# A change to a kernel

A Trainium2 kernel in raw Bass. Each change is traced through the code before it is run; then its result is given, and at the end why.

## The inputs

From the reference program:

~~~python
kernel_name = 'mk_decoder_preln_d1_seqx_r8_6cd3f8'
~~~

The reference program's inputs, by name, type and shape:

~~~text
x: float32 [8, 128, 256]
ctx_2048: float32 [8, 128, 256]
L0_attn_Wq: float32 [256, 256]
L0_attn_bq: float32 [256]
L0_attn_Wk: float32 [256, 64]
L0_attn_bk: float32 [64]
L0_attn_Wv: float32 [256, 64]
L0_attn_bv: float32 [64]
L0_attn_Wo: float32 [256, 256]
L0_attn_bo: float32 [256]
L0_ffn_gate_w: float32 [16, 256]
L0_ffn_sgate_w: float32 [1, 256]
L0_ffn_w13: float32 [16, 352, 256]
L0_ffn_w2: float32 [16, 256, 176]
L0_ffn_shared_gate_up_w: float32 [1408, 256]
L0_ffn_shared_down_w: float32 [256, 704]
~~~

## The kernel

This version passes the check below. Parts that the changes do not touch are left out, as marked.

~~~python
from contextlib import ExitStack
import numpy as np
import concourse.bass as bass
from concourse import mybir
F32 = mybir.dt.float32
F32R = mybir.dt.float32r
BF16 = mybir.dt.bfloat16
U32 = mybir.dt.uint32
U16 = mybir.dt.uint16
ALU = mybir.AluOpType
ACT = mybir.ActivationFunctionType
AX = mybir.AxisListType
B, T, D = 8, 128, 256
NH, DH, NG = 16, 16, 4
PAD = 32
BLK = 4
ROWT = 4
KC = D // 128
QKV = NH * DH + 2 * NG * DH
ROT = NH * DH + NG * DH
TOPK = 4
NE, HE, HS = 16, 176, 704
HID = NE * HE + HS
NC = -(-HID // 128)
RING = 4
PARTS = 3
NCO = NE + 1
HALF = 512
NHALF = B * T // HALF
HB = B // NHALF
WROW = KC * 256 + D
SCALE = DH ** -0.5
EPS = 1e-5
MASKED = -1e30
WARM = (11, 2, 10, 3)
def decoder_layer(nc, x_in, ctx_in, wqkv_in, bqkv_in, wo_in, bo_in, rope_in, masks_in, gate_in,
                  chunks_in, select_in, ident_in, iota_in, out):
    ctx = ExitStack()
    with ctx:
        def sb(name, shape, dt=F32):
            return ctx.enter_context(nc.sbuf_tensor(name, shape, dt))
        def bank(name, dt=F32):
            return ctx.enter_context(nc.psum_tensor(name, [128, 2048 // mybir.dt.size(dt)], dt))
        def sem(name):
            return ctx.enter_context(nc.semaphore(name))
        ident = sb("ident", [128, 128])
        ident_b = sb("ident_b", [128, 128], BF16)
        masks = sb("masks", [128, 2, BLK * 128], BF16)
        rope = sb("rope", [128, 2, ROT])
        wqkv = sb("wqkv", [128, KC, QKV])
        bqkv = sb("bqkv", [128, QKV])
        wo = sb("wo", [128, KC, D])
        bo = sb("bo", [128, D])
        gate = sb("gate", [128, KC, NCO + 1])
        gate_h = sb("gate_h", [128, KC, NCO + 1], F32R)
        gate_l = sb("gate_l", [128, KC, NCO + 1], F32R)
        iota = sb("iota", [128, NE])
        expo = sb("expo", [128, B])
        euler = sb("euler", [128, 1])
        zero_b = sb("zero_b", [1, HALF], BF16)
        x = sb("x", [128, B + 1, D])
        ctx_sb = sb("ctx_sb", [128, B, D])
        x2 = sb("x2", [128, B, D])
        x3 = sb("x3", [128, B, D])
        stat1 = sb("stat1", [128, B, 6])
        mv1 = sb("mv1", [128, B + 1, 2])
        ve1 = sb("ve1", [128, B])
        rstd1 = sb("rstd1", [128, B + 1])
        xth = sb("xth", [128, KC, B * T], F32R)
        xtl = sb("xtl", [128, KC, B * T], F32R)
        xn1 = sb("xn1", [128, D])
        xt1 = sb("xt1", [128, KC, 128])
        qkv = sb("qkv", [128, QKV])
        turned = sb("turned", [128, ROT])
        swapped = sb("swapped", [128, ROT])
        q_pad = sb("q_pad", [128, BLK, ROWT, PAD])
        k_pad = sb("k_pad", [128, NG, PAD])
        v_pad = sb("v_pad", [128, NG, PAD])
# ... lines 79 to 100 left out
        logits_t = sb("logits_t", [NCO + 1, B * T])
        logits = sb("logits", [128, B, NCO])
        top_l = sb("top_l", [128, B])
        ex = sb("ex", [128, B, NE])
        ex_g = sb("ex_g", [128, B])
        ex_g1 = sb("ex_g1", [128, B])
        ex_sum = sb("ex_sum", [128, B])
# ... lines 108 to 110 left out
        top_f = sb("top_f", [128, B, 8])
        picked = sb("picked", [128, TOPK, B, NE])
        coef = sb("coef", [128, B, NCO])
        coef_r = sb("coef_r", [128, 2, B, NCO])
# ... lines 115 to 119 left out
        sel = sb("sel", [PARTS * NCO, RING, 128], BF16)
        silu = sb("silu", [128, 2, HALF])
        gu = sb("gu", [128, 2, HALF])
        hid = sb("hid", [128, 2, HALF])
        hid_h = sb("hid_h", [128, 2, HALF], F32R)
        hid_l = sb("hid_l", [128, 2, HALF], F32R)
        y_t = sb("y_t", [128, KC, HALF])
        y = sb("y", [128, NHALF * 2, 2, D])
        pb = [bank(f"bank{i}") for i in range(8)]
        ps_s = [pb[g][:, :] for g in range(ROWT)]
        ps_x, ps_q, ps_o, ps_w = pb[4], pb[5], pb[6], pb[7]
        ps_g, ps_u, ps_c, ps_y, ps_t = [pb[0], pb[1]], [pb[2], pb[3]], pb[4], [pb[5], pb[6]], pb[7]
# ... lines 132 to 140 left out
        zeros_ready = sem("zeros_ready")
        pads_ready = sem("pads_ready")
        ident_b_ready = sem("ident_b_ready")
        gate_h_ready = sem("gate_h_ready")
# ... lines 145 to 194 left out
        route = sem("route")
        shifted_ready = sem("shifted_ready")
        exps_ready = sem("exps_ready")
        coef_ready = sem("coef_ready")
        coef_psum = sem("coef_psum")
# ... lines 200 to 216 left out
        SELF, CROSS = 0, 1
        def store(sp, half, pair):
            m = 2 * half + pair
            sp.wait_ge(y_ready, m + 1)
            b = m * 2
            sp.dma_start(out[b:b + 2].rearrange("b p d -> p b d"), y[:, m, :, :]).then_inc(y_stored, 16)
        @block.sync
        def _(sp):
# ... lines 225 to 231 left out
            def load_chunk(n, c, r):
                if not isinstance(n, int) or n >= RING:
                    sp.wait_ge(wl_ready, n - RING + 1)
                    sp.wait_ge(co_psum, n - RING + 1)
                sp.dma_start(w_raw[:, r, :], chunks_in[bass.ds(c, 1)].rearrange("c p n -> p (c n)")).then_inc(w_loaded[r], 16)
                sp.dma_start(sel[:, r, :].bitcast(U16), select_in[bass.ds(c, 1)].rearrange("c p n -> p (c n)")).then_inc(w_loaded[r], 16)
            for half in range(NHALF):
                for r in range(RING):
                    load_chunk(half * NC + r, r, r)
                with sp.Fori(1, NC // RING) as turn:
                    for r in range(RING):
                        load_chunk(turn * RING + (half * NC + r), turn * RING + r, r)
            for half in range(NHALF):
                for pair in range(2):
                    store(sp, half, pair)
            sp.wait_ge(y_stored, 16 * NHALF * 2)
        @block.gpsimd
        def _(pool):
            pool.memset(zero_b[:, :], 0.0).then_inc(zeros_ready, 1)
            pool.memset(q_pad[:, :, :, :], 0.0).then_inc(pads_ready, 1)
            pool.memset(k_pad[:, :, :], 0.0).then_inc(pads_ready, 1)
            pool.memset(v_pad[:, :, :], 1.0).then_inc(pads_ready, 1)
            pool.memset(expo[:, :], -0.5).then_inc(pads_ready, 1)
            pool.memset(euler[:, :], float(np.e)).then_inc(pads_ready, 1)
            pool.memset(rstd1[:, B:B + 1], 0.0).then_inc(pads_ready, 1)
            pool.memset(mv1[:, B:B + 1, :], 0.0).then_inc(pads_ready, 1)
            pool.memset(qc_pad[:, :, :, :], 0.0).then_inc(pads_ready, 1)
            pool.memset(c_pad[:, :, :, :], 1.0).then_inc(pads_ready, 1)
            pool.memset(x[:, B, :], 0.0).then_inc(pads_ready, 1)
            pool.wait_ge(pads_ready, 10)
            pool.wait_ge(var1_ready, 1)
            pool.tensor_tensor(rstd1[:, 0:2], ve1[:, 0:2], expo[:, 0:2], ALU.pow).then_inc(rstd1_ready, 1)
            pool.wait_ge(ident_loaded, 16)
            pool.tensor_copy(ident_b[:, :], ident[:, :]).then_inc(ident_b_ready, 1)
            pool.wait_ge(var1_ready, 2)
            pool.tensor_tensor(rstd1[:, 2:B], ve1[:, 2:B], expo[:, 2:B], ALU.pow).then_inc(rstd1_ready, 1)
            pool.wait_ge(x_first, 16)
            pool.wait_ge(x_rest, 16)
            pool.wait_ge(wo_loaded, 32)
            for b in range(B):
                ins = pool.tensor_tensor(x2[:, b, :], x[:, b, :], bo[:, :], ALU.add)
            ins.then_inc(xb_ready, 1)
            pool.wait_ge(ctx_loaded, 16)
            def inverse_deviation(kind, b):
                pool.wait_ge(ve_ready[kind], b + 1)
                pool.tensor_tensor(rstd2[:, kind:kind + 1], ve2[:, kind:kind + 1], expo[:, 0:1], ALU.pow
                                   ).then_inc(rstd_ready[kind], 1)
            def pad_context(c):
                if not isinstance(c, int) or c:
                    pool.wait_ge(values_psum[CROSS], 2 * c)
                pool.tensor_copy(c_pad[:, :, :, 0:DH],
                                 ctx_sb[:, bass.ds(c, 1), :].rearrange("p b (j g d) -> p (b j) g d", j=BLK, g=ROWT)
                                 ).then_inc(c_pad_ready, 1)
            def iteration(t, cross_on, tail_on):
                if cross_on:
                    pad_context(t - 1)
                if tail_on:
                    inverse_deviation(CROSS, t - 2)
                inverse_deviation(SELF, t)
            iteration(0, False, False)
            iteration(1, True, False)
            with pool.Fori(2, B) as t:
                iteration(t, True, True)
            pad_context(B - 1)
            inverse_deviation(CROSS, B - 2)
            def low_part(n, r):
                pool.wait_ge(wh_ready, n + 1)
                pool.tensor_tensor(w_l[:, r, :], w_raw[:, r, :], w_h[:, r, :].bitcast(F32), ALU.subtract
                                   ).then_inc(wl_ready, 1)
            def route_exps(half):
                bs = slice(half * HB, (half + 1) * HB)
                pool.wait_ge(shifted_ready, 2 * half + 2)
                pool.tensor_tensor(ex[:, bs, :], euler[:, :].unsqueeze(2).broadcast_to([128, HB, NE]), ex[:, bs, :],
                                   ALU.pow).then_inc(exps_ready, 1)
                pool.tensor_tensor(ex_g[:, bs], euler[:, :].broadcast_to([128, HB]), ex_g[:, bs],
                                   ALU.pow).then_inc(exps_ready, 1)
            low_part(0, 0)
            route_exps(0)
            low_part(1, 1)
            inverse_deviation(CROSS, B - 1)
            low_part(2, 2)
            low_part(3, 3)
            for r in range(RING):
                low_part(RING + r, r)
                if r == 0:
                    route_exps(1)
            with pool.Fori(2 * RING, NHALF * NC, RING) as n:
                for r in range(RING):
                    low_part(n + r, r)
        @block.scalar
        def _(act):
            act.dma_start(ident[:, :], ident_in).then_inc(ident_loaded, 16)
            act.dma_start(bqkv[:, :], bqkv_in.partition_broadcast(128)).then_inc(rope_loaded, 16)
            act.dma_start(masks[:, :, :].bitcast(U16), masks_in).then_inc(masks_loaded, 16)
            act.dma_start(bo[:, :], bo_in.partition_broadcast(128)).then_inc(wo_loaded, 16)
            act.dma_start(wo[:, :, :], wo_in.rearrange("(k p) n -> p k n", p=128)).then_inc(wo_loaded, 16)
            def front_a(f):
                act.wait_ge(xt1_psum, f + 1)
                act.activation(xt1[:, :, :], ps_w[:, 0:KC * 128].rearrange("p (k n) -> p k n", k=KC), ACT.Copy
                               ).then_inc(xt1_ready, 1)
            def front_c(f):
                act.wait_ge(qkt_psum, f + 1)
                act.activation(qt[:, :, :], ps_q[:, :].rearrange("p (j n) -> p j n", j=BLK), ACT.Copy, scale=SCALE
                               ).then_inc(qt_ready, 1)
            def cross_q(c):
                act.wait_ge(qc_psum, c + 1)
                act.activation(qtc[:, :, :], ps_q[:, :].rearrange("p (j n) -> p j n", j=BLK), ACT.Copy, scale=SCALE
                               ).then_inc(qtc_ready, 1)
            def exps(kind, b, u):
                for g in (2 * u, 2 * u + 1):
                    act.wait_ge(max_ready[kind], 4 * b + g + 1)
                    for j in range(BLK):
                        ins = act.activation(probs[:, g, j, :], ps_s[g][:, 128 * j:128 * j + 128], ACT.Exp,
                                             bias=neg_max[:, g, j:j + 1])
                    ins.then_inc(probs_ready[kind], 1)
            def take_probs_t(kind, b, g):
                act.wait_ge(probs_t_psum[kind], 4 * b + g + 1)
                act.activation(probs_t[:, g, :, :], ps_s[g].rearrange("p (j n) -> p j n", j=BLK), ACT.Copy
                               ).then_inc(probs_t_ready[kind][g // 2], 1)
            def take_values(b):
                act.wait_ge(values_psum[CROSS], 2 * b + 2)
                act.activation(values_tc[:, :, :], ps_o[:, :].rearrange("p (j n) -> p j n", j=BLK), ACT.Copy
                               ).then_inc(values_taken[CROSS], 1)
            def take_attn_t(b):
                act.wait_ge(attn_t_psum, b + 1)
                act.activation(attn_t[:, :, :], ps_x[:, 0:KC * 128].rearrange("p (k n) -> p k n", k=KC), ACT.Copy
                               ).then_inc(attn_t_ready, 1)
            def take_xth(b, source):
                act.wait_ge(xt3_psum, b + 1)
                act.activation(xth[:, :, bass.ds(b * T, T)],
                               source[:, 0:KC * 128].rearrange("p (k n) -> p k n", k=KC), ACT.Copy
                               ).then_inc(xth_ready, 1)
            def take_logits_t(half):
                act.wait_ge(lt_psum, half + 1)
                act.activation(logits_t[:, half * HALF:(half + 1) * HALF], ps_w[0:NCO + 1, :], ACT.Copy
                               ).then_inc(lt_ready, 1)
            def take_coefs(half):
                act.wait_ge(coef_psum, half + 1)
                act.activation(coef_t[:, half * HALF:(half + 1) * HALF], ps_w[0:PARTS * NCO, :].bitcast(BF16)[:, 0:HALF],
                               ACT.Copy).then_inc(coef_t_ready, 1)
            def iteration(t, cross_on, tail_on):
                if tail_on:
                    take_values(t - 2)
                exps(SELF, t, 0)
                front_a(t + 1)
                exps(SELF, t, 1)
                if cross_on:
                    cross_q(t - 1)
                take_probs_t(SELF, t, 2)
                if tail_on:
                    take_xth(t - 2, ps_x)
                if cross_on:
                    exps(CROSS, t - 1, 0)
                    exps(CROSS, t - 1, 1)
                take_attn_t(t)
# ... lines 387 to 389 left out
            front_a(0)
            front_c(0)
            iteration(0, False, False)
            iteration(1, True, False)
            with act.Fori(2, B) as t:
                iteration(t, True, True)
            def high_part(n, r, m):
                act.wait_ge(w_loaded[r], 32 * (m + 1))
                if not isinstance(n, int) or n >= RING:
                    act.wait_ge(down_done, n - RING + 1)
                act.activation(w_h[:, r, :], w_raw[:, r, :], ACT.Copy).then_inc(wh_ready, 1)
            high_part(0, 0, 0)
            take_values(B - 2)
            take_logits_t(0)
            cross_q(B - 1)
            high_part(1, 1, 0)
            take_xth(B - 2, ps_x)
            exps(CROSS, B - 1, 0)
            exps(CROSS, B - 1, 1)
            take_probs_t(CROSS, B - 1, 1)
            take_probs_t(CROSS, B - 1, 2)
            take_values(B - 1)
            take_coefs(0)
            def chunk(n, k, q, ahead=True):
                if ahead:
                    r = (k + 2) % RING
                    high_part(n + 2, r, q + (k + 2) // RING)
                act.wait_ge(up_psum, 2 * n + 1)
                if not isinstance(n, int) or n >= 2:
                    act.wait_ge(gu_ready, n - 1)
                act.activation(silu[:, k % 2, :], ps_g[k % 2][:, :], ACT.Silu).then_inc(silu_ready, 1)
                act.wait_ge(hid_ready, n + 1)
                if not isinstance(n, int) or n >= 2:
                    act.wait_ge(down_done, n - 1)
                act.activation(hid_h[:, k % 2, :], hid[:, k % 2, :], ACT.Copy).then_inc(hidh_ready, 1)
            turns = NC // RING
            for half in range(NHALF):
                if half == 0:
                    for k in range(RING):
                        chunk(k, k, 0)
                        if k == 0:
                            take_xth(B - 1, ps_w)
                        if k == 1:
                            take_logits_t(1)
                    first = 1
                else:
                    first = 0
                with act.Fori(first, turns - 1) as i:
                    q = half * turns + i
                    for k in range(RING):
                        chunk(q * RING + k, k, q)
                q = half * turns + turns - 1
                for k in range(RING):
                    chunk(q * RING + k, k, q, ahead=half == 0 or k < RING - 2)
                    if half == 0 and k == 2:
                        take_coefs(1)
                act.wait_ge(down_done, (half + 1) * NC)
                act.activation(y_t[:, 0, :], ps_y[0][:, :], ACT.Copy).then_inc(yt_ready, 1)
        @block.vector
        def _(dve):
            def one(ap, i):
                return ap[:, bass.ds(i, 1), :].rearrange("p b d -> p (b d)")
            links = [0]
            def link(ins):
                links[0] += 1
                ins.then_inc(chain1, 1)
                dve.wait_ge(chain1, links[0])
            def first_norms(bs):
                done = bs.start
                for b in range(bs.start, bs.stop):
                    dve.bn_stats(stat1[:, b, :], x[:, b, :]).then_inc(stats1_ready, 1)
                for b in range(bs.start, bs.stop):
                    dve.wait_ge(stats1_ready, done + b + 1)
                    dve.bn_aggr(mv1[:, b, :], stat1[:, b, :]).then_inc(stats1_ready, 1)
                dve.wait_ge(stats1_ready, 2 * bs.stop)
                dve.tensor_scalar(ve1[:, bs], mv1[:, bs, 1], EPS, None, ALU.add).then_inc(var1_ready, 1)
            def front_n(f):
                dve.wait_ge(xt1_psum, f)
                dve.tensor_scalar(xn1[:, :], one(x, f), mv1[:, bass.ds(f, 1), 0], rstd1[:, bass.ds(f, 1)], ALU.subtract, ALU.mult).then_inc(xn1_ready, 1)
            def front_r(f):
                dve.wait_ge(qkv_psum, f + 1)
                dve.tensor_tensor(qkv[:, :], ps_w[:, 0:QKV], bqkv[:, :], ALU.add).then_inc(qkv_ready, 1)
                dve.wait_ge(qkv_ready, f + 1)
                halves = qkv[:, 0:ROT].rearrange("p (h s i) -> p h s i", s=2, i=DH // 2)
                sines = rope[:, 1, :].rearrange("p (h s i) -> p h s i", s=2, i=DH // 2)
                turn = swapped[:, :].rearrange("p (h s i) -> p h s i", s=2, i=DH // 2)
                dve.tensor_tensor(turned[:, :], qkv[:, 0:ROT], rope[:, 0, :], ALU.mult).then_inc(rope_step, 1)
                dve.tensor_tensor(turn[:, :, 0, :], halves[:, :, 1, :], sines[:, :, 0, :], ALU.mult).then_inc(rope_step, 1)
                dve.tensor_tensor(turn[:, :, 1, :], halves[:, :, 0, :], sines[:, :, 1, :], ALU.mult).then_inc(rope_step, 1)
            def front_p(f):
                dve.wait_ge(rope_step, 3 * (f + 1))
                nq = NH * DH
                dve.tensor_tensor(q_pad[:, :, :, 0:DH].rearrange("p j g d -> p g j d"),
                                  turned[:, 0:nq].rearrange("p (g j d) -> p g j d", g=NG, j=BLK),
                                  swapped[:, 0:nq].rearrange("p (g j d) -> p g j d", g=NG, j=BLK), ALU.add
                                  ).then_inc(qk_ready, 1)
                dve.tensor_tensor(k_pad[:, :, 0:DH],
                                  turned[:, nq:ROT].rearrange("p (g d) -> p g d", g=NG),
                                  swapped[:, nq:ROT].rearrange("p (g d) -> p g d", g=NG), ALU.add).then_inc(qk_ready, 1)
            def front_v(f):
                if not isinstance(f, int) or f:
                    dve.wait_ge(values_psum[SELF], 2 * f)
                dve.tensor_copy(v_pad[:, :, 0:DH], qkv[:, ROT:QKV].rearrange("p (g d) -> p g d", g=NG)
                                ).then_inc(v_ready, 1)
            def front_k(f):
                dve.wait_ge(qkt_psum, f + 1)
                dve.tensor_copy(kt[:, :], ps_w[:, 0:128]).then_inc(kt_ready, 1)
            def row_max(kind, b, u):
                for g in (2 * u, 2 * u + 1):
                    dve.wait_ge(scores_psum[kind], 4 * b + g + 1)
                    dve.tensor_reduce(neg_max[:, g, :], ps_s[g].rearrange("p (j n) -> p j n", j=BLK), AX.X, ALU.max,
                                      negate=True).then_inc(max_ready[kind], 1)
            def take_probs_t(kind, b, g):
                dve.wait_ge(probs_t_psum[kind], 4 * b + g + 1)
                dve.tensor_copy(probs_t[:, g, :, :], ps_s[g].rearrange("p (j n) -> p j n", j=BLK)
                                ).then_inc(probs_t_ready[kind][g // 2], 1)
            def take_values(b):
                dve.wait_ge(values_psum[SELF], 2 * b + 2)
                dve.tensor_copy(values_t[:, :, :], ps_o[:, :].rearrange("p (j n) -> p j n", j=BLK)
                                ).then_inc(values_taken[SELF], 1)
            def normalise(kind, b, inverse, result):
# ... lines 511 to 514 left out
                if kind == SELF:
                    heads = heads.rearrange("p (j g) c -> p j g c", j=BLK)
                    dve.tensor_tensor(result[:, :].rearrange("p (g j d) -> p j g d", g=NG, j=BLK), heads[:, :, :, 0:DH],
                                      inverse[:, :].rearrange("p (j g) -> p j g", j=BLK).unsqueeze(3).broadcast_to([128, BLK, NG, DH]),
                                      ALU.mult).then_inc(attn_ready[kind], 1)
                else:
                    dve.tensor_tensor(result[:, :].rearrange("p (h d) -> p h d", h=NH), heads[:, :, 0:DH],
                                      inverse[:, :].unsqueeze(2).broadcast_to([128, NH, DH]), ALU.mult
                                      ).then_inc(attn_ready[kind], 1)
            def carry_wait(i):
                dve.memset(spare[:, i:i + 1], 0.0)
            def statistics(kind, b):
                rows, rows_ready = ((x2, x2_ready), (x3, x3_ready))[kind]
                dve.wait_ge(rows_ready, b + 1)
                carry_wait(2 * kind)
                dve.bn_stats(stat2[:, kind, :], one(rows, b)).then_inc(stat_ready[kind], 1)
                dve.wait_ge(stat_ready[kind], b + 1)
                carry_wait(2 * kind + 1)
                dve.bn_aggr(mv2[:, kind, :], stat2[:, kind, :]).then_inc(mv_ready[kind], 1)
                dve.wait_ge(mv_ready[kind], b + 1)
                dve.tensor_scalar(ve2[:, kind:kind + 1], mv2[:, kind, 1:2], EPS, None, ALU.add
                                  ).then_inc(ve_ready[kind], 1)
            def cross_rows(b):
                normalise(CROSS, b, inv_c, attn_c)
                dve.wait_ge(attn_ready[CROSS], b + 1)
                dve.tensor_tensor(one(x3, b), attn_c[:, :], one(x2, b), ALU.add).then_inc(x3_ready, 1)
            def third_norm(b):
                dve.wait_ge(rstd_ready[CROSS], b + 1)
                dve.tensor_scalar(xn3[:, :], one(x3, b), mv2[:, CROSS, 0:1], rstd2[:, CROSS:CROSS + 1],
                                  ALU.subtract, ALU.mult).then_inc(xn3_ready, 1)
            def take_xtl(b, source):
                dve.wait_ge(xth_ready, b + 1)
                cols = bass.ds(b * T, T)
                dve.tensor_tensor(xtl[:, :, cols], source[:, 0:KC * 128].rearrange("p (k n) -> p k n", k=KC),
                                  xth[:, :, cols].bitcast(F32), ALU.subtract).then_inc(xtl_ready, 1)
            def take_keys(c):
                dve.wait_ge(ct_psum, c + 1)
                dve.tensor_copy(ktc[:, :, :], ps_x[:, :].rearrange("p (j n) -> p j n", j=BLK)).then_inc(ktc_ready, 1)
            def iteration(t, cross_on, tail_on):
# ... lines 554 to 558 left out
                if not cross_on and not tail_on:
                    dve.wait_ge(x_rest, 16)
                    first_norms(slice(2, B))
                if cross_on:
                    take_keys(t - 1)
# ... lines 564 to 581 left out
                    take_probs_t(CROSS, t - 1, 0)
                front_k(t + 1)
                if cross_on:
                    take_probs_t(CROSS, t - 1, 1)
                front_v(t + 1)
                if cross_on:
                    take_probs_t(CROSS, t - 1, 3)
                dve.wait_ge(wo_psum, t + 1)
                if isinstance(t, int):
                    dve.wait_ge(xb_ready, 1)
                dve.tensor_tensor(one(x2, t), ps_w[:, 0:D], one(x2, t), ALU.add).then_inc(x2_ready, 1)
                statistics(SELF, t)
                dve.wait_ge(rstd_ready[SELF], t + 1)
                dve.tensor_scalar(qc_pad[:, :, :, 0:DH],
                                  one(x2, t).rearrange("p (j g d) -> p j g d", j=BLK, g=ROWT),
                                  mv2[:, SELF, 0:1], rstd2[:, SELF:SELF + 1], ALU.subtract, ALU.mult
                                  ).then_inc(xn2_ready, 1)
            dve.wait_ge(x_first, 16)
            dve.wait_ge(pads_ready, 10)
            first_norms(slice(0, 2))
            dve.wait_ge(rstd1_ready, 1)
            front_n(0)
            dve.wait_ge(rope_loaded, 32)
            front_r(0)
            front_p(0)
            front_v(0)
            front_k(0)
            iteration(0, False, False)
            dve.wait_ge(rstd1_ready, 2)
            dve.wait_ge(gate_loaded, 32)
            dve.tensor_copy(gate_h[:, :, :], gate[:, :, :]).then_inc(gate_h_ready, 1)
            dve.wait_ge(gate_h_ready, 1)
            dve.tensor_tensor(gate_l[:, :, :], gate[:, :, :], gate_h[:, :, :].bitcast(F32), ALU.subtract
                              ).then_inc(gate_l_ready, 1)
            iteration(1, True, False)
            with dve.Fori(2, B) as t:
                iteration(t, True, True)
            def over(ap, n):
                return ap.unsqueeze(2).broadcast_to([128, HB, n])
            def route_shift(half):
                bs = slice(half * HB, (half + 1) * HB)
                dve.wait_ge(logits_psum, half + 1)
                link(dve.tensor_copy(logits[:, bs, :],
                                     ps_w[:, 0:HB * (NCO + 1)].rearrange("p (b e) -> p b e", b=HB)[:, :, 0:NCO]))
                link(dve.tensor_reduce(top_l[:, bs], logits[:, bs, 0:NE], AX.X, ALU.max))
                dve.tensor_tensor(ex[:, bs, :], logits[:, bs, 0:NE], over(top_l[:, bs], NE), ALU.subtract
                                  ).then_inc(shifted_ready, 1)
                dve.tensor_scalar(ex_g[:, bs], logits[:, bs, NE], -1.0, 88.0, ALU.mult, ALU.min
                                  ).then_inc(shifted_ready, 1)
            def route_top(half):
                bs = slice(half * HB, (half + 1) * HB)
                dve.wait_ge(exps_ready, 2 * half + 2)
                dve.tensor_scalar(ex_g1[:, bs], ex_g[:, bs], 1.0, None, ALU.add).then_inc(chain1, 1)
                dve.tensor_reduce(ex_sum[:, bs], ex[:, bs, :], AX.X, ALU.add).then_inc(chain1, 1)
                links[0] += 2
                for b in range(bs.start, bs.stop):
                    dve.max(top_v[:, b, :], ex[:, b, :]).then_inc(route, 1)
                for b in range(bs.start, bs.stop):
                    dve.wait_ge(route, 2 * bs.start + b - bs.start + 1)
                    dve.max_index(top_i[:, b, :], top_v[:, b, :], ex[:, b, :]).then_inc(route, 1)
                dve.wait_ge(chain1, links[0])
                dve.reciprocal(ex_inv[:, bs], ex_sum[:, bs]).then_inc(chain1, 1)
                dve.reciprocal(coef[:, bs, NE], ex_g1[:, bs]).then_inc(chain1, 1)
                links[0] += 2
                dve.wait_ge(route, 2 * bs.stop)
                link(dve.tensor_copy(top_f[:, bs, :], top_i[:, bs, :]))
            def route_pick(half):
                bs = slice(half * HB, (half + 1) * HB)
                for k in range(TOPK):
                    dve.tensor_tensor(picked[:, k, bs, :], iota[:, :].unsqueeze(1).broadcast_to([128, HB, NE]),
                                      over(top_f[:, bs, k], NE), ALU.is_equal).then_inc(chain1, 1)
                    links[0] += 1
                dve.wait_ge(chain1, links[0])
                for k in range(TOPK):
                    dve.tensor_tensor(picked[:, k, bs, :], picked[:, k, bs, :], over(top_v[:, bs, k], NE), ALU.mult
                                      ).then_inc(chain1, 1)
                    links[0] += 1
                dve.wait_ge(chain1, links[0])
            def route_sum(half):
                bs = slice(half * HB, (half + 1) * HB)
                link(dve.tensor_tensor(picked[:, 0:2, bs, :], picked[:, 0:2, bs, :], picked[:, 2:4, bs, :], ALU.add))
                link(dve.tensor_tensor(picked[:, 0, bs, :], picked[:, 0, bs, :], picked[:, 1, bs, :], ALU.add))
                link(dve.tensor_tensor(coef[:, bs, 0:NE], picked[:, 0, bs, :], over(ex_inv[:, bs], NE), ALU.mult))
            def route_parts(half):
                bs = slice(half * HB, (half + 1) * HB)
                link(dve.tensor_copy(coef_b[:, bs, 0, :], coef[:, bs, :]))
                link(dve.tensor_tensor(coef_r[:, 0, bs, :], coef[:, bs, :], coef_b[:, bs, 0, :], ALU.subtract))
                link(dve.tensor_copy(coef_b[:, bs, 1, :], coef_r[:, 0, bs, :]))
                link(dve.tensor_tensor(coef_r[:, 1, bs, :], coef_r[:, 0, bs, :], coef_b[:, bs, 1, :], ALU.subtract))
                dve.tensor_copy(coef_b[:, bs, 2, :], coef_r[:, 1, bs, :]).then_inc(coef_ready, 1)
# ... lines 672 to 688 left out
            def chunk(n, k):
                dve.wait_ge(silu_ready, n + 1)
                dve.wait_ge(up_psum, 2 * n + 2)
                dve.tensor_tensor(gu[:, k % 2, :], silu[:, k % 2, :], ps_u[k % 2][:, :], ALU.mult).then_inc(gu_ready, 1)
                dve.wait_ge(gu_ready, n + 1)
                dve.wait_ge(co_psum, n + 1)
                if not isinstance(n, int) or n >= 2:
                    dve.wait_ge(hidl_ready, n - 1)
                dve.tensor_tensor(hid[:, k % 2, :], gu[:, k % 2, :], ps_c[:, :], ALU.mult).then_inc(hid_ready, 1)
                dve.wait_ge(hidh_ready, n + 1)
                dve.tensor_tensor(hid_l[:, k % 2, :], hid[:, k % 2, :], hid_h[:, k % 2, :].bitcast(F32), ALU.subtract
                                  ).then_inc(hidl_ready, 1)
            def finish(half):
                dve.wait_ge(down_done, (half + 1) * NC)
                dve.tensor_copy(y_t[:, 1, :], ps_y[1][:, :]).then_inc(yt_ready, 1)
            def sum_rows(half, pair):
                m = 2 * half + pair
                dve.wait_ge(y_psum, m + 1)
                dve.tensor_tensor(y[:, m, :, :], ps_t[:, :].rearrange("p (b d) -> p b d", b=2),
                                  x3[:, 2 * m:2 * m + 2, :], ALU.add).then_inc(y_ready, 1)
# ... lines 709 to 714 left out
            for k in range(RING):
                chunk(RING + k, k)
                [route_top, route_pick, route_sum, route_parts][k](1)
            with dve.Fori(2 * RING, NC, RING) as n:
                for k in range(RING):
                    chunk(n + k, k)
            finish(0)
            for k in range(RING):
                chunk(NC + k, k)
                if 1 <= k < 3:
                    sum_rows(0, k - 1)
            with dve.Fori(NC + RING, 2 * NC, RING) as n:
                for k in range(RING):
                    chunk(n + k, k)
# ... lines 729 to 732 left out
        def _(pe):
            def front_a(f):
                pe.wait_ge(xn1_ready, f + 1)
                if not isinstance(f, int) or f >= 2:
                    pe.wait_ge(x2_ready, f - 1)
                for k in range(KC):
                    ins = pe.transpose(ps_w[:, 128 * k:128 * k + 128], xn1[:, 128 * k:128 * k + 128], ident[:, :])
                ins.then_inc(xt1_psum, 1)
            def front_b(f):
                pe.wait_ge(xt1_ready, f + 1)
                for k in range(KC):
                    ins = pe.matmul(ps_w[:, 0:QKV], xt1[:, k, :], wqkv[:, k, :], start=k == 0, stop=k == KC - 1)
                ins.then_inc(qkv_psum, 1)
            def front_c(f):
                pe.wait_ge(qk_ready, 2 * f + 2)
                if not isinstance(f, int) or f >= 2:
                    pe.wait_ge(qtc_ready, f - 1)
                for j in range(BLK):
                    pe.transpose(ps_q[:, 128 * j:128 * j + 128], q_pad[:, j, :, :].rearrange("p g d -> p (g d)"),
                                 ident[:, :])
                pe.transpose(ps_w[:, 0:128], k_pad[:, :, :].rearrange("p g d -> p (g d)"), ident[:, :]
                             ).then_inc(qkt_psum, 1)
            def scores(kind, b, u):
                queries = qt if kind == SELF else qtc
                for g in (2 * u, 2 * u + 1):
                    pe.matmul(ps_s[g], ident_b[:, :], masks[:, kind, :], start=True, stop=False)
                for j in range(BLK):
                    for g in (2 * u, 2 * u + 1):
                        rows = slice(PAD * g, PAD * g + DH)
                        keys = kt[rows, :] if kind == SELF else ktc[rows, j, :]
                        ins = pe.matmul(ps_s[g][:, 128 * j:128 * j + 128], queries[rows, j, :], keys,
                                        start=False, stop=j == BLK - 1)
                        if j == BLK - 1:
                            ins.then_inc(scores_psum[kind], 1)
            def transpose_probs(kind, b, u):
                for g in (2 * u, 2 * u + 1):
                    pe.wait_ge(probs_ready[kind], 4 * b + g + 1)
                    for j in range(BLK):
                        ins = pe.transpose(ps_s[g][:, 128 * j:128 * j + 128], probs[:, g, j, :], ident[:, :])
                    ins.then_inc(probs_t_psum[kind], 1)
            def values(kind, b, u):
# ... lines 774 to 776 left out
                for g in (2 * u, 2 * u + 1):
                    out_rows = slice(PAD * g, PAD * g + PAD)
                    if kind == SELF:
                        ins = pe.matmul(ps_o[out_rows, :], v_pad[:, g, :],
                                        probs_t[:, g, :, :].rearrange("p j n -> p (j n)"), start=True, stop=True)
                        continue
                    for j in range(BLK):
                        ins = pe.matmul(ps_o[out_rows, 128 * j:128 * j + 128], c_pad[:, j, g, :], probs_t[:, g, j, :],
                                        start=True, stop=True)
                ins.then_inc(values_psum[kind], 1)
            def turn_values(kind, b):
                pe.wait_ge(values_taken[kind], b + 1)
                for j in range(BLK):
                    ins = pe.transpose(ps_o[:, 128 * j:128 * j + 128], (values_t if kind == SELF else values_tc)[:, j, :],
                                       ident[:, :])
                ins.then_inc(rows_psum[kind], 1)
            def turn_attn(b):
                pe.wait_ge(attn_ready[SELF], b + 1)
                for k in range(KC):
                    ins = pe.transpose(ps_x[:, 128 * k:128 * k + 128], attn[:, 128 * k:128 * k + 128], ident[:, :])
                ins.then_inc(attn_t_psum, 1)
            def project(b):
                pe.wait_ge(attn_t_ready, b + 1)
                pe.wait_ge(kt_ready, b + 2)
                for k in range(KC):
                    ins = pe.matmul(ps_w[:, 0:D], attn_t[:, k, :], wo[:, k, :], start=k == 0, stop=k == KC - 1)
                ins.then_inc(wo_psum, 1)
            def cross_keys(c):
                pe.wait_ge(c_pad_ready, c + 1)
                pe.wait_ge(attn_t_ready, c + 1)
                for j in range(BLK):
                    ins = pe.transpose(ps_x[:, 128 * j:128 * j + 128],
                                       c_pad[:, j, :, :].rearrange("p g d -> p (g d)"), ident[:, :])
                ins.then_inc(ct_psum, 1)
            def cross_queries(c):
                pe.wait_ge(xn2_ready, c + 1)
                pe.wait_ge(qt_ready, c + 2)
                for j in range(BLK):
                    ins = pe.transpose(ps_q[:, 128 * j:128 * j + 128],
                                       qc_pad[:, j, :, :].rearrange("p g d -> p (g d)"), ident[:, :])
                ins.then_inc(qc_psum, 1)
            def third_norm(b, target):
                pe.wait_ge(xn3_ready, b + 1)
                for k in range(KC):
                    ins = pe.transpose(target[:, 128 * k:128 * k + 128], xn3[:, 128 * k:128 * k + 128], ident[:, :])
                ins.then_inc(xt3_psum, 1)
# ... lines 823 to 865 left out
            def three(outs, pairs_h, pairs_l, first, last):
                n = len(pairs_h)
                todo = [(pairs_h[k][0], pairs_h[k][1]) for k in range(n)]
                todo += [(pairs_h[k][0], pairs_l[k][1]) for k in range(n)]
                todo += [(pairs_l[k][0], pairs_h[k][1]) for k in range(n)]
                for i, (w, m) in enumerate(todo):
                    ins = pe.matmul(outs, w, m, start=first and i == 0, stop=last and i == len(todo) - 1,
                                    skip_group_check=not (first and last))
                return ins
            def route_logits(half):
                pe.wait_ge(gate_l_ready, 1)
                pe.wait_ge(xtl_ready, (half + 1) * HB)
                cols = slice(half * HALF, (half + 1) * HALF)
                three(ps_w[0:NCO + 1, :],
                      [(gate_h[:, k, :], xth[:, k, cols]) for k in range(KC)],
                      [(gate_l[:, k, :], xtl[:, k, cols]) for k in range(KC)], True, True).then_inc(lt_psum, 1)
            def turn_logits(half):
                pe.wait_ge(lt_ready, half + 1)
                for i in range(HB):
                    b = half * HB + i
                    ins = pe.transpose(ps_w[:, (NCO + 1) * i:(NCO + 1) * (i + 1)], logits_t[:, T * b:T * b + T],
                                       ident[0:NCO + 1, 0:NCO + 1])
                ins.then_inc(logits_psum, 1)
            def turn_coefs(half):
                pe.wait_ge(coef_ready, half + 1)
                for i in range(HB):
                    ins = pe.transpose(ps_w[0:PARTS * NCO, :].bitcast(BF16)[:, T * i:T * i + T],
                                       coef_b[:, half * HB + i, :, :].rearrange("p s e -> p (s e)"), ident_b[:, :])
                ins.then_inc(coef_psum, 1)
            def keep_clock(n):
                for _ in range(n):
                    pe.matmul(ps_s[0], zero_b[0:1, 0:128], zero_b[0:1, :], start=True, stop=True)
            pe.wait_ge(zeros_ready, 1)
            keep_clock(WARM[0])
            pe.wait_ge(ident_loaded, 16)
            pe.wait_ge(pads_ready, 10)
            front_a(0)
            keep_clock(WARM[1])
            pe.wait_ge(wqkv_loaded, 16)
            front_b(0)
            keep_clock(WARM[2])
            front_c(0)
            keep_clock(WARM[3])
            pe.wait_ge(ident_b_ready, 1)
            pe.wait_ge(masks_loaded, 16)
            pe.wait_ge(wo_loaded, 32)
            iteration(0, False, False)
            iteration(1, True, False)
            with pe.Fori(2, B) as t:
                iteration(t, True, True)
            pe.wait_ge(x2_ready, B)
            route_logits(0)
            turn_values(CROSS, B - 2)
            cross_keys(B - 1)
# ... lines 920 to 931 left out
            def rows_of(n, k, half, early=False):
                cols = slice(half * HALF, (half + 1) * HALF)
                pe.wait_ge(wl_ready, n + 1)
                for part in range(2):
                    if not early:
                        pe.wait_ge([silu_ready, gu_ready][part], n - 1)
                    weights = [slice(256 * c + 128 * part, 256 * c + 128 * part + 128) for c in range(KC)]
                    three([ps_g, ps_u][part][k % 2][:, :],
                          [(w_h[:, k, weights[c]], xth[:, c, cols]) for c in range(KC)],
                          [(w_l[:, k, weights[c]], xtl[:, c, cols]) for c in range(KC)], True, True).then_inc(up_psum, 1)
            def coefs_of(n, k, half):
                if not isinstance(n, int) or n:
                    pe.wait_ge(hid_ready, n)
                pe.matmul(ps_c[:, :], sel[:, k, :], coef_t[:, half * HALF:(half + 1) * HALF], start=True, stop=True
                          ).then_inc(co_psum, 1)
            def up(n, k, half):
                rows_of(n, k, half)
                coefs_of(n, k, half)
            def down(n, k, last=False):
                pe.wait_ge(hidl_ready, n + 1)
                for m in range(KC):
                    rows = slice(KC * 256 + 128 * m, KC * 256 + 128 * m + 128)
                    ins = three(ps_y[m][:, :], [(w_h[:, k, rows], hid_h[:, k % 2, :])],
                                [(w_l[:, k, rows], hid_l[:, k % 2, :])], False, last)
                ins.then_inc(down_done, 1)
            def open_rows():
                for m in range(KC):
                    pe.matmul(ps_y[m][:, :], zero_b[0:1, 0:128], zero_b[0:1, :], start=True, stop=False,
                              skip_group_check=True)
            def turn_rows(half, pair):
                m = 2 * half + pair
                pe.wait_ge(yt_ready, 2 * half + 2)
                if m:
                    pe.wait_ge(y_ready, m)
                for i in range(2):
                    for k in range(KC):
                        at = T * (2 * pair + i)
                        ins = pe.transpose(ps_t[:, D * i + 128 * k:D * i + 128 * k + 128], y_t[:, k, at:at + T],
                                           ident[:, :])
                ins.then_inc(y_psum, 1)
            rows_of(0, 0, 0, early=True)
            turn_values(CROSS, B - 1)
            turn_coefs(0)
            rows_of(1, 1, 0, early=True)
            pe.wait_ge(coef_t_ready, 1)
            pe.wait_ge(xtl_ready, B - 1)
# ... lines 978 to 992 left out
            down(3, 3)
            for half in range(NHALF):
                if half:
                    for k in range(RING):
                        up(half * NC + k + 1, (k + 1) % RING, half)
                        if k == 0:
                            pe.wait_ge(yt_ready, 2 * half)
                            open_rows()
                        down(half * NC + k, k)
                        if k < 2:
                            turn_rows(half - 1, k)
                with pe.Fori(half * NC + RING, (half + 1) * NC - RING, RING) as n:
                    for k in range(RING):
                        up(n + k + 1, (k + 1) % RING, half)
                        down(n + k, k)
                for k in range(RING):
                    n = (half + 1) * NC - RING + k
                    if k < RING - 1:
                        up(n + 1, k + 1, half)
                    elif half + 1 < NHALF:
                        pe.wait_ge(coef_t_ready, 2)
                        up(n + 1, 0, half + 1)
# ... lines 1015 to 1017 left out
            for pair in range(2):
                turn_rows(NHALF - 1, pair)
def bf16_bits(table):
    return (table.astype(np.float32).view(np.uint32) >> 16).astype(np.uint16)
def lay_out(inputs):
    a = {k: np.asarray(v) for k, v in inputs.items()}
    f = np.float32
    got = {"x_in": a["x"], "ctx_in": a["ctx_2048"]}
    got["wqkv_in"] = np.concatenate([a["L0_attn_Wq"], a["L0_attn_Wk"], a["L0_attn_Wv"]], axis=1)
    got["bqkv_in"] = np.concatenate([a["L0_attn_bq"], a["L0_attn_bk"], a["L0_attn_bv"]])
    got["wo_in"] = a["L0_attn_Wo"]
    got["bo_in"] = a["L0_attn_bo"]
    half = DH // 2
    freq = (1.0 / f(10000.0) ** (np.arange(half, dtype=f) * f(2.0) / f(DH))).astype(f)
    angle = (np.arange(T, dtype=f)[:, None] * freq[None, :]).astype(f)
    cos, sin = np.cos(angle).astype(f), np.sin(angle).astype(f)
    heads = ROT // DH
    got["rope_in"] = np.stack([np.tile(np.concatenate([cos, cos], 1), (1, heads)),
                               np.tile(np.concatenate([-sin, sin], 1), (1, heads))], axis=1).astype(f)
    i, j = np.arange(T)[:, None], np.arange(T)[None, :]
    seen = [(i >= j) & ((j >= i - 64) | (j < 4)), i >= j]
    got["masks_in"] = np.stack([np.tile(np.where(s, 0.0, MASKED), (1, BLK)) for s in seen], axis=1)
    got["masks_in"] = bf16_bits(got["masks_in"])
    got["gate_in"] = np.concatenate([a["L0_ffn_gate_w"], a["L0_ffn_sgate_w"], np.zeros((1, D), f)]).T
    none = np.zeros((NC * 128 - HID, D), f)
    w13, shared = a["L0_ffn_w13"], a["L0_ffn_shared_gate_up_w"]
    g = np.concatenate([w13[:, :HE].reshape(-1, D), shared[:HS], none])
    u = np.concatenate([w13[:, HE:].reshape(-1, D), shared[HS:], none])
    d = np.concatenate([a["L0_ffn_w2"].transpose(0, 2, 1).reshape(-1, D), a["L0_ffn_shared_down_w"].T, none])
    gu = np.stack([g.reshape(NC, 128, KC, 128), u.reshape(NC, 128, KC, 128)], axis=1)
    gu = gu.transpose(0, 4, 3, 1, 2).reshape(NC, 128, KC * 256)
    got["chunks_in"] = np.concatenate([gu, d.reshape(NC, 128, D)], axis=2)
    owner = np.minimum(np.arange(NC * 128) // HE, NE)
    one = (owner.reshape(NC, 1, 128) == np.arange(NCO)[None, :, None])
    got["select_in"] = bf16_bits(np.tile(one, (1, PARTS, 1)))
# ... lines 1053 to 1055 left out
def kernel(**inputs):
    import concourse.bacc as bacc
    from concourse.bass_utils import run_bass_kernel_spmd
    arrays = lay_out(inputs)
    nc = bacc.Bacc("TRN2", target_bir_lowering=False, num_devices=1)
    args = {k: nc.dram_tensor(f"{k}_dram", v.shape, mybir.dt.from_np(v.dtype), kind="ExternalInput").ap()
            for k, v in arrays.items()}
    out = nc.dram_tensor("out_dram", (B, T, D), F32, kind="ExternalOutput").ap()
    decoder_layer(nc, out=out, **args)
    r = run_bass_kernel_spmd(nc, [{f"{k}_dram": v for k, v in arrays.items()}], core_ids=[0])
    return r.results[0]["out_dram"]
~~~

## The check

Each version is built for the chip and then run in the instruction-level simulator with its race detector on. The run must end, and the outputs must be finite and agree with the reference within bounds. A version can fail by a data race, a semaphore race, a deadlock, NaN or inf, wrong values, a read of memory that it has not written, or a refusal by the build. The simulator fills memory that was never written with NaN and refuses most reads of bytes that still belong to an earlier tile. The race detector takes semaphore waits and drains, with what follows from them, as order. Queue order serves between TensorE's matmuls and transposes, except in the row-tile case below; on another engine it does not order a compute instruction's write after an earlier compute instruction's read, whatever the distance. It also counts as data races, when nothing orders them, two engines on one PSUM bank and 32-partition quadrant, reads included; two matmuls from different row tiles of one tiling mode into one bank and quadrant; and two Pool instructions in which different Q7 cores both read or both write the same 16 partitions, the cores being counted from each operand's start partition. A wait on an engine's compute instruction covers its earlier compute instructions. Most reads of SBUF or PSUM bytes last written under another tensor's name are refused, padding included.

## Change 1, to the kernel above

~~~diff
--- before.py
+++ after.py
@@ -56,8 +56,7 @@
         gate_l = sb("gate_l", [128, KC, NCO + 1], F32R)
         iota = sb("iota", [128, NE])
         expo = sb("expo", [128, B])
-        euler = sb("euler", [128, 1])
-        zero_b = sb("zero_b", [1, HALF], BF16)
+        zero_b = sb("zero_b", [128, HALF], BF16)
         x = sb("x", [128, B + 1, D])
         ctx_sb = sb("ctx_sb", [128, B, D])
         x2 = sb("x2", [128, B, D])
@@ -252,7 +251,6 @@
             pool.memset(k_pad[:, :, :], 0.0).then_inc(pads_ready, 1)
             pool.memset(v_pad[:, :, :], 1.0).then_inc(pads_ready, 1)
             pool.memset(expo[:, :], -0.5).then_inc(pads_ready, 1)
-            pool.memset(euler[:, :], float(np.e)).then_inc(pads_ready, 1)
             pool.memset(rstd1[:, B:B + 1], 0.0).then_inc(pads_ready, 1)
             pool.memset(mv1[:, B:B + 1, :], 0.0).then_inc(pads_ready, 1)
             pool.memset(qc_pad[:, :, :, :], 0.0).then_inc(pads_ready, 1)
@@ -298,24 +296,12 @@
                 pool.wait_ge(wh_ready, n + 1)
                 pool.tensor_tensor(w_l[:, r, :], w_raw[:, r, :], w_h[:, r, :].bitcast(F32), ALU.subtract
                                    ).then_inc(wl_ready, 1)
-            def route_exps(half):
-                bs = slice(half * HB, (half + 1) * HB)
-                pool.wait_ge(shifted_ready, 2 * half + 2)
-                pool.tensor_tensor(ex[:, bs, :], euler[:, :].unsqueeze(2).broadcast_to([128, HB, NE]), ex[:, bs, :],
-                                   ALU.pow).then_inc(exps_ready, 1)
-                pool.tensor_tensor(ex_g[:, bs], euler[:, :].broadcast_to([128, HB]), ex_g[:, bs],
-                                   ALU.pow).then_inc(exps_ready, 1)
             low_part(0, 0)
-            route_exps(0)
             low_part(1, 1)
             inverse_deviation(CROSS, B - 1)
             low_part(2, 2)
             low_part(3, 3)
-            for r in range(RING):
-                low_part(RING + r, r)
-                if r == 0:
-                    route_exps(1)
-            with pool.Fori(2 * RING, NHALF * NC, RING) as n:
+            with pool.Fori(RING, NHALF * NC, RING) as n:
                 for r in range(RING):
                     low_part(n + r, r)
         @block.scalar
@@ -365,6 +351,11 @@
                 act.wait_ge(lt_psum, half + 1)
                 act.activation(logits_t[:, half * HALF:(half + 1) * HALF], ps_w[0:NCO + 1, :], ACT.Copy
                                ).then_inc(lt_ready, 1)
+            def route_exps(half):
+                bs = slice(half * HB, (half + 1) * HB)
+                act.wait_ge(shifted_ready, half + 1)
+                act.activation(ex[:, bs, :], ex[:, bs, :], ACT.Exp).then_inc(exps_ready, 1)
+                act.activation(ex_g[:, bs], logits[:, bs, NE], ACT.Exp, scale=-1.0).then_inc(exps_ready, 1)
             def take_coefs(half):
                 act.wait_ge(coef_psum, half + 1)
                 act.activation(coef_t[:, half * HALF:(half + 1) * HALF], ps_w[0:PARTS * NCO, :].bitcast(BF16)[:, 0:HALF],
@@ -405,6 +396,7 @@
             high_part(1, 1, 0)
             take_xth(B - 2, ps_x)
             exps(CROSS, B - 1, 0)
+            route_exps(0)
             exps(CROSS, B - 1, 1)
             take_probs_t(CROSS, B - 1, 1)
             take_probs_t(CROSS, B - 1, 2)
@@ -431,6 +423,8 @@
                             take_xth(B - 1, ps_w)
                         if k == 1:
                             take_logits_t(1)
+                        if k == 2:
+                            route_exps(1)
                     first = 1
                 else:
                     first = 0
@@ -625,8 +619,6 @@
                                      ps_w[:, 0:HB * (NCO + 1)].rearrange("p (b e) -> p b e", b=HB)[:, :, 0:NCO]))
                 link(dve.tensor_reduce(top_l[:, bs], logits[:, bs, 0:NE], AX.X, ALU.max))
                 dve.tensor_tensor(ex[:, bs, :], logits[:, bs, 0:NE], over(top_l[:, bs], NE), ALU.subtract
-                                  ).then_inc(shifted_ready, 1)
-                dve.tensor_scalar(ex_g[:, bs], logits[:, bs, NE], -1.0, 88.0, ALU.mult, ALU.min
                                   ).then_inc(shifted_ready, 1)
             def route_top(half):
                 bs = slice(half * HB, (half + 1) * HB)
@@ -894,7 +886,7 @@
                 ins.then_inc(coef_psum, 1)
             def keep_clock(n):
                 for _ in range(n):
-                    pe.matmul(ps_s[0], zero_b[0:1, 0:128], zero_b[0:1, :], start=True, stop=True)
+                    pe.matmul(ps_s[0], zero_b[:, 0:128], zero_b[:, :], start=True, stop=True)
             pe.wait_ge(zeros_ready, 1)
             keep_clock(WARM[0])
             pe.wait_ge(ident_loaded, 16)
~~~

### Trace

1. The diff, hunk by hunk.
 - Hunk 1 drops the SBUF tensor `euler` and widens `zero_b` from [1, 512] to [128, 512] BF16.
 - Hunk 2 drops `pool.memset(euler[:, :], float(np.e)).then_inc(pads_ready, 1)`.
 - Hunk 3 drops the Pool `route_exps` and its two calls. It folds chunks 4..7 into `pool.Fori(RING, NHALF * NC, RING)`.
 - Hunk 4 adds a Scalar `route_exps`: wait on `shifted_ready` at half + 1, Exp on `ex` in place, Exp of -`logits[:, bs, NE]` into `ex_g`, two increments of `exps_ready`.
 - Hunk 5 calls it with 0 between the two cross `exps`.
 - Hunk 6 calls it with 1 after `chunk(2, 2, 0)`.
 - Hunk 7 drops the Vector write of `ex_g` and its `shifted_ready` increment.
 - Hunk 8 makes `keep_clock` use all 128 partitions of `zero_b`, output still in bank 0.

2. Hunk 1, space and names. A [1, 512] BF16 tensor takes 1024 bytes of every partition's address range, and so does [128, 512]. `euler` frees its bytes. The allocation does not grow. Does any printed line still name `euler`? Its uses were the memset and the two `pow` instructions, all removed. Nothing is left undefined.

3. Hunk 8, operands. `zero_b[:, 0:128]` as weights gives K = 128, M = 128. `zero_b[:, :]` gives N = 512, so the output is 512 fp32, one bank. `pool.memset(zero_b[:, :], 0.0).then_inc(zeros_ready, 1)` now covers 128 partitions, and `pe.wait_ge(zeros_ready, 1)` precedes the first use. `open_rows` still uses row 0, which that memset also writes. These matmuls are legal and ordered.

4. Hunk 2, the counter. Does the total of `pads_ready` still meet its waits? The increments before the change, in Pool order, are:
 - `q_pad` 1
 - `k_pad` 2
 - `v_pad` 3
 - `expo` 4
 - `euler` 5
 - `rstd1` 6
 - `mv1` 7
 - `qc_pad` 8
 - `c_pad` 9
 - `x` 10

 After the change they are `q_pad` 1, `k_pad` 2, `v_pad` 3, `expo` 4, `rstd1` 5, `mv1` 6, `qc_pad` 7, `c_pad` 8, `x` 9. The semaphore stops at 9.

5. The waits on it. Pool has `pool.wait_ge(pads_ready, 10)` directly after the memsets. Vector has `dve.wait_ge(pads_ready, 10)` before `first_norms(slice(0, 2))`. TensorE has `pe.wait_ge(pads_ready, 10)` before `front_a(0)`. No hunk touches any of the three.

6. Can a tenth increment come from elsewhere? The Pool body is printed whole, and it contains no other `pads_ready` increment. Left-out lines of the Scalar and Vector blocks lie inside `iteration` or later parts. Vector would have to get past its own wait first, and Scalar stops at `front_a(0)`, which waits for `xt1_psum`, posted only by TensorE after its wait. The left-out opening of the sync block (225 to 231) sits where the input loads belong. A DMA increments by 16, so one on `pads_ready` would already have made the original wait of 10 meaningless as a count of ten memsets. The count of ten printed increments against a wait of 10 fits the passing code exactly.

7. Following the stop. Pool holds at 9 < 10 and never reaches `rstd1_ready`, `ident_b_ready` or `xb_ready`. Vector holds at 9 < 10, so `var1_ready` and `xn1_ready` stay 0. TensorE runs 11 warm matmuls, passes `ident_loaded` and holds at 9 < 10, so `xt1_psum` stays 0. Scalar issues its loads and holds in `front_a(0)` at `act.wait_ge(xt1_psum, f + 1)`. Sync can load ring slots 0..3. Its loop then needs `wl_ready` at least 1, which comes from Pool's `low_part`. All five streams stand still.

8. Hunk 3, the Pool loop. NC = ceil(3520 / 128) = 28, so the loop covers n = 4, 8, ..., 52 and r = 0..3, chunks 4..55. With the first four printed calls that is 56 in all, as before. The wait `wh_ready` at n + 1 is unchanged in meaning, and slot n % 4 = r holds.

9. Hunks 4 and 7, counts. Vector now posts `shifted_ready` once per half, to 1 then 2, and Scalar waits for 1 then 2. Scalar posts `exps_ready` twice per half, to 2 and 4, and `route_top` waits for `2 * half + 2`, which is 2 then 4. These match. The `logits` copy is closed by `link` before the `ex` subtraction posts, so Scalar's read of `logits[:, bs, NE]` is ordered after its write. The first write of `ex_g` is Scalar's own. Vector's read of it in `route_top` comes after `exps_ready`.

10. Hunk 4, values. The old clamp at 88 is gone. Exp of -logit would overflow only for a gate logit below about -88, and the printed lines give no input scale that suggests this. Even inf + 1 followed by a reciprocal would give 0 for the coefficient, though inf itself would be present on the way. This stays minor. SBUF operands and Exp are legal on ScalarE.

11. Hunks 5 and 6, placement. `route_exps(0)` needs `route_shift(0)`, whose call lies in left-out Vector lines, so its place against the cross maxima cannot be settled. `route_exps(1)` comes after chunk 2, and Vector's `route_top(1)` follows chunk 4. The call of `route_shift(1)` is left out as well. Neither point is reached in this version.

12. Weighing. The missing tenth increment of `pads_ready` stops Pool, Vector and TensorE near their start on every schedule, before any newly added Scalar instruction can run. The early warm matmuls are ordered and write only bank 0, so nothing printed fails ahead of it. The clamp and the placement questions rank far below. The forecast is a run that never ends, with three engines waiting for 10 while the semaphore holds 9.

Verdict before the run: it deadlocks (chance of passing: 2 in 100).

### Result

The version deadlocked.

~~~text
DeadlockException: Deadlock detected!
simulate(): machine quiescent with 22 timeline(s) still parked — deadlock:
  core 0 I-1586: parked on SemWait { wait: SyncWait { sync_type: semaphore, id: 110, ant_name: Some("pads_ready"), wait_mode: sem_ge_imm, wait_value: Some(10), wait_reg: None }, receive_overhead_ns: 12 }
  core 0 I-245: parked on SemWait { wait: SyncWait { sync_type: semaphore, id: 110, ant_name: Some("pads_ready"), wait_mode: sem_ge_imm, wait_value: Some(10), wait_reg: None }, receive_overhead_ns: 8 }
  core 0 I-338: parked on SemWait { wait: SyncWait { sync_type: semaphore, id: 120, ant_name: Some("xt1_psum"), wait_mode: sem_ge_imm, wait_value: Some(1), wait_reg: None }, receive_overhead_ns: 8 }
[cut]
~~~

## Trying a fix

Steps 4, 5 and 7 found this fault. The message, cut after three entries, shows two parked streams wanting `pads_ready` at 10, where nine increments remain, and one wanting `xt1_psum` at 1, which TensorE posts only behind that wait. The three waits must ask for 9.

~~~diff
--- before.py
+++ after.py
@@ -257,5 +257,5 @@
             pool.memset(c_pad[:, :, :, :], 1.0).then_inc(pads_ready, 1)
             pool.memset(x[:, B, :], 0.0).then_inc(pads_ready, 1)
-            pool.wait_ge(pads_ready, 10)
+            pool.wait_ge(pads_ready, 9)
             pool.wait_ge(var1_ready, 1)
             pool.tensor_tensor(rstd1[:, 0:2], ve1[:, 0:2], expo[:, 0:2], ALU.pow).then_inc(rstd1_ready, 1)
@@ -592,5 +592,5 @@
                                   ).then_inc(xn2_ready, 1)
             dve.wait_ge(x_first, 16)
-            dve.wait_ge(pads_ready, 10)
+            dve.wait_ge(pads_ready, 9)
             first_norms(slice(0, 2))
             dve.wait_ge(rstd1_ready, 1)
@@ -891,5 +891,5 @@
             keep_clock(WARM[0])
             pe.wait_ge(ident_loaded, 16)
-            pe.wait_ge(pads_ready, 10)
+            pe.wait_ge(pads_ready, 9)
             front_a(0)
             keep_clock(WARM[1])
~~~

Nine memsets now meet three waits for 9, and each wait still covers every remaining memset, so the start is both open and ordered. The count adds no risk. What the deadlock hid is the placement of the Scalar `route_exps`: call 1 stands before `chunk(3, 3, 0)` and would lock if Vector's `route_shift(1)`, in left-out lines, came after its own chunk 3. Likely it comes earlier, so a pass is expected. Chance of passing: 82 in 100.

The patched version passed the check.

The run confirms that the three lowered waits are enough: all streams end and the outputs pass; the patched version was not run on a chip. The patch cures the fault, since 9 is the full count of the remaining memsets, and gives up nothing of the change. The forecast guessed at the left-out place of `route_shift(1)`; the pass shows that the placement does not deadlock. The three hunks were tested only together.

## Why change 1 failed

The rule comes from the code: a wait for at least n ends only if the increments that can reach it add up to at least n. In the passing kernel the `euler` memset supplied the one that is now missing, so count and waits agreed exactly, with nothing to spare.

A chip would hang as well, since no instruction posts the missing increment; the Trainium skill's page on debugging hangs names unsatisfiable semaphore waits as a usual cause.

The trace in hindsight. The forecast was right, and steps 4 to 7 decided it. Step 7's picture of Scalar held at `xt1_psum` agrees with the message.

Recounted: 3520 / 128 rounds up to 28, the Pool loop covers chunks 4 to 55, and `exps_ready` reaches 2 and 4.

Step 6 argued in part from left-out lines 225 to 231; the message confirms that no tenth increment comes. Step 6 also placed every left-out line of the Vector block inside `iteration` or later, but lines 511 to 514 stand in `normalise`, defined before it. No printed call ahead of Vector's wait on `pads_ready` reaches `normalise`, so the conclusion of the step is not changed. Step 11 left the placement of `route_exps` open because the calls of `route_shift` are left out; the pass of the patched version settles that it does not deadlock. Step 10's doubt about the dropped clamp at 88 applies to the patched version too; its pass shows finite outputs within the bounds for the check's inputs.

To carry over. When a change deletes an instruction that carries a `then_inc` on a shared counting semaphore, recount the remaining increments and compare them with every engine's wait on that semaphore, including waits far from the edited lines.
